# A change to a kernel

A Trainium2 kernel in raw Bass. Each change is traced through the code before it is run; then its result is given, and at the end why.

## The inputs

From the reference program:

~~~python
kernel_name = 'mk_adj_resnorm_d4_adj_r2_c228e2'
~~~

The reference program's inputs, by name, type and shape:

~~~text
x: float32 [4096, 64]
adj: int32 [4096, 4096]
L0_gnn_entity_embs: float32 [4096, 64]
L0_gnn_W: float32 [64, 64]
L0_gnn_a: float32 [128, 1]
L1_gnn_W: float32 [64, 64]
L1_gnn_a: float32 [128, 1]
L2_gnn_a: float32 [128, 1]
L3_gnn_a: float32 [128, 1]
~~~

## The kernel

This version passes the check below. Parts that the changes do not touch are left out, as marked.

~~~python
import math
from contextlib import ExitStack
import concourse.bass as bass
from concourse import mybir
ALU = mybir.AluOpType
ACT = mybir.ActivationFunctionType
AX = mybir.AxisListType
F32 = mybir.dt.float32
BF16 = mybir.dt.bfloat16
U8 = mybir.dt.uint8
I32 = mybir.dt.int32
U16 = mybir.dt.uint16
F8 = mybir.dt.float8e4
RMAX = bass.bass_isa.ReduceOp.max
P = 128
# ... lines 16 to 18 left out
EPS = 1e-5
MAX_BOUND = 32.0
STEP = 270 / 16
KS = 32
LEVEL = 13.5
RANGE = 500.0
MAX_SQUARES = 1e8
GUARD = 39.75
TOP = 10.0
W_TOP = 60.0
# ... lines 29 to 37 stand in the diff
TURN_FROM = (2, 0, -2)
EMPTY_AFTER = (3, 2, 0)
# ... lines 40 to 47 stand in the diff
LAG = 7
SUMS_AT, TURN_AT, TURNED_AT = 8, 10, 12
MAGIC = float(0x5F3759DF)
def build(nc, x, adj, ent, W0, a0, W1, a1, a2, a3, out):
    N, F = x.shape
    NB = N // P
    SB = 4
    NS = NB // SB
    CW = SB * P
# ... lines 57 to 61 left out
    LAYERS = 4
    HALF = N // 2
    TR = 4
    MR = 4
    STEPS = 2 * (LAYERS - 1)
    HB = NB // 2
    NT = NB // SB
    ctx = ExitStack()
    with ctx:
        def sb(name, shape, dt):
            return ctx.enter_context(nc.sbuf_tensor(name, shape, dt))
# ... lines 73 to 77 left out
        agg = sb("agg", [P, NB, F1], F32)
        tmp = sb("tmp", [P, NB, F1], F32)
# ... lines 80 to 84 left out
        acol = sb("acol", [F, LAYERS, 2], F32)
        arep = sb("arep", [F, 2 * LAYERS, P], F32)
        wt = sb("wt", [F, 2, F], F32)
        wrow = sb("wrow", [P, LAYERS, 2, F], F32)
# ... lines 89 to 91 left out
        scol = sb("scol", [P, NB], F32)
        dcol = sb("dcol", [P, NB], F32)
        ycol = sb("ycol", [P, NB], F32)
        st = sb("st", [P, 8, NB], F32)
        ext = sb("ext", [P, 4], F32)
        exta = sb("exta", [P, 4], F32)
        drow = sb("drow", [P, N], F32)
        nat = sb("nat", [P, 2, SB, N], BF16)
# ... lines 100 to 106 stand in the diff
        numF = sb("numF", [P, 2 * CW], F32)
        bins = sb("bins", [P, CW], BF16)
        both = sb("both", [KS, CW], BF16)
        fold = sb("fold", [P, F], F32)
        foldb = sb("foldb", [P, KS], BF16)
        onesb = sb("onesb", [KS, P], BF16)
        pick4 = sb("pick4", [P, 1], F32)
# ... lines 114 to 123 left out
        fst = sb("fst", [P, 10, NB], F32)
        bound = sb("bound", [P, 6, LAYERS - 1], F32)
        eps = sb("eps", [P, 1], F32)
        dless = sb("dless", [P, NB], F32)
        wcol = sb("wcol", [P, NB], F32)
# ... lines 129 to 150 left out
        NW = [nat[:, 0, k].bitcast(F32).rearrange("p (q t) -> p t q", t=2 * NT) for k in range(SB)]
        M = [stg[:, m].rearrange("p b i -> p (b i)") for m in range(2)]
        MW = [M[m].bitcast(U16).rearrange("p (t i) -> p t i", t=NT) for m in range(2)]
        M8 = [M[m].bitcast(F8).rearrange("p (t i k) -> p t i k", t=NT, k=SB) for m in range(2)]
        mring = [M[u // 2][:, HALF * SB * (u % 2):HALF * SB * (u % 2 + 1)] for u in range(MR)]
        mtile = [mring[u].bitcast(F8).rearrange("p (i k) -> p i k", k=SB) for u in range(MR)]
        Wall = ctx.enter_context(nc.psum_tensor("Wall", [P, RING * 512], F32))
        Rall = ctx.enter_context(nc.psum_tensor("Rall", [P, 2 * 512], F32))
# ... lines 159 to 163 left out
        Qw = Rall[:, 0:2 * F].rearrange("p (t f) -> p t f", f=F)
        Qs = Rall[:, 512:640].rearrange("p (k b) -> p k b", b=HB)
# ... lines 166 to 183 left out
        mask_t = maskT.rearrange("p (t i) -> p t i", t=NT)
# ... lines 185 to 188 left out
        L = [path | {n: sem(f"{n}_{l}") for n in (
            "ext_ready", "ext_all", "elu_in", "elu_out", "left", "go") + tuple(
                f"landed{i}" for i in range(2))} for l in range(LAYERS)]
        Z = {n: sem("z_" + n) for n in (
            "ext_ready", "ext_all", "squares", "squares_all", "zeroed", "w_ready", "lev_ready", "cols_ready",
            "values_ready", "ind_ready", "x_kept", "s_turned", "s_out", "s_rows", "warep_ok", "xt_mm", "xt_ok", "row_mm", "row_ok", "binned", "turned", "evacuated", "counted",
            "bins", "folded", "levels", "x_ok", "e_full", "t_used", "num_ok", "nat_mm", "agg_ok",
            "y_full", "stored0", "stored1", "adj0", "adj1", "adj2", "adj3", "left", "go", "x_again")}
# ... lines 197 to 203 stand in the diff
            return 1 if l == 0 else (l + 1) % 2
        def res(l):
            return 0 if l == 0 else (l + 1) % 2
        def dst(l):
            return 0 if l == 0 else l % 2
        DVE_B = tuple(b for b in range(NB) if b not in POOL_B)
        ND, NP = len(DVE_B), len(POOL_B)
        def made(g, b):
            return g * ND + sum(1 for m in DVE_B if m < b), g * NP + sum(1 for m in POOL_B if m < b)
        def number(d, blocks):
            return d // len(blocks) * NB + blocks[d % len(blocks)]
        def parts(f):
            return f // 2, f % 2
# ... lines 217 to 229 left out
        def _(sp):
# ... lines 231 to 251 left out
            def mask_load(n):
                g, t = n // NT, n % NT
                at = HALF * SB * (g % 2)
                sp.dma_start(mring[n % MR], mask_t[:, t, at:at + HALF * SB]).then_inc(C[f"mask{n % MR}"], 16)
            def out_rows(f):
                half = f % 2
                sp.wait_ge(C["r_turned"], f + 1)
                for q in range(4):
                    sp.dma_start(row_q[q, HB * half:HB * half + HB, :],
                                 rT[32 * q + HB * half:32 * q + HB * half + HB, :]).then_inc(C["r_out"], 16)
            def in_rows(f):
                i = slice(HALF * (f % 2), HALF * (f % 2) + HALF)
                sp.wait_ge(C["r_out"], 16 * 4 * (f + 1))
                sp.dma_start(drow[:, i], rowD[i].partition_broadcast(P)).then_inc(C["rows"], 16)
            def fast():
                sp.wait_ge(Z["stored1"], 16 * NS // 2)
                sp.wait_ge(Z["y_full"], NB * NS)
                for n in range(2, STEPS * NT):
                    if n >= MR:
                        d, q = made((n - MR) // NT, (n - MR) % NT * SB + SB)
                        sp.wait_ge(C["tiles"], d)
# ... lines 273 to 281 stand in the diff
                    sp.wait_ge(C[f"mask{u}"], 16)
                sp.wait_ge(C["rows"], 16)
                sp.wait_ge(Z["stored1"], 16 * NS // 2)
                sp.wait_ge(Z["left"], 4)
                sp.dma_start(h[0][:, :, 0:F], x_v).then_inc(Z["x_again"], 16)
                sp.dma_start(h[1][:, :, 0:F], ent_v).then_inc(Z["x_again"], 16)
                sp.wait_ge(Z["x_again"], 32)
                sp.drain().then_inc(Z["go"], 1)
                for l in range(LAYERS):
                    general(l)
                    clear(l)
            for s in range(NS):
                sp.wait_ge(Z["evacuated"], 2 * SB * (s + 1))
                sp.dma_start(mask_t[:, :, CW * SB * s:CW * SB * (s + 1)],
                             M[s % 2].rearrange("p (t i) -> p t i", t=NT)).then_inc(Z[f"stored{s % 2}"], 16)
                if s == 1:
# ... lines 298 to 300 left out
                    i = slice(2 * CW, N)
# ... lines 302 to 312 left out
            for half in range(2):
                sp.wait_ge(C["half_out"], half + 1)
                b = slice(HB * half, HB * half + HB)
                sp.dma_start(out_v[:, b], h[dst(LAYERS - 1)][:, b, 0:F]).then_inc(out_ready, 16)
            sp.wait_ge(out_ready, 32)
        @block.gpsimd
        def _(pool):
# ... lines 320 to 350 left out
            def others():
                for l in range(LAYERS):
# ... lines 353 to 355 left out
                    if l + 1 < LAYERS:
# ... lines 357 to 362 left out
            pool.wait_ge(Z["squares"], 1)
# ... lines 364 to 375 left out
            def larger(g, b):
                half, par = g % 2, (1 + g // 2) % 2
                q = made(g, b)[1]
                if b == POOL_B[0]:
                    pool.wait_ge(C["rows"], 16 * (g + 1))
                    pool.wait_ge(C["q_ready"], g // 2 * 2 + 1)
                if b == min(m for m in POOL_B if m >= HB):
                    pool.wait_ge(C["q_ready"], g // 2 * 2 + 2)
                if q < TR:
                    pool.wait_ge(Z["t_used"], NT * NS - TR + q + 1)
                else:
                    pool.wait_ge(C["used"], number(q - TR, POOL_B) + 1)
                nc.gpsimd.tensor_scalar(TP[:, q % TR, :], drow[:, HALF * half:HALF * half + HALF],
                                        BIG, qcol[:, par, b:b + 1], ALU.min, ALU.max).then_inc(C["p_max"], 1)
            def masked(g, b):
                n, q = (g * NB + b) // SB, made(g, b)[1]
                pool.wait_ge(C[f"mask{n % MR}"], 16 * (n // MR + 1))
                pool.wait_ge(C["p_max"], q + 1)
                nc.gpsimd.tensor_tensor(TP[:, q % TR, :], TP[:, q % TR, :], mtile[n % MR][:, :, b % SB],
                                        ALU.mult).then_inc(C["ptiles"], 1)
            def fast():
                for g in range(STEPS):
                    larger(g, POOL_B[0])
                    for m in range(NP):
                        if m + 1 < NP:
                            larger(g, POOL_B[m + 1])
                        masked(g, POOL_B[m])
            branch(pool, fast, others)
        @block.tensor
        def _(pe):
# ... lines 406 to 422 left out
            def tile(g, b):
                values = VW[(1 + g // 2) % 2]
                if b % HB == 0:
                    pe.wait_ge(C["vw_ready"], (g // 2) * 2 + 1 + b // HB)
                d, q = made(g, b)
                if b in POOL_B:
                    pe.wait_ge(C["ptiles"], q + 1)
                    t = TP[:, q % TR, :]
                else:
                    pe.wait_ge(C["tiles"], d + 1)
                    t = T[:, d % TR, :]
                for c in range(SB):
                    a = F * (c % 2)
                    if b == 0 and g and a == 0:
                        pe.wait_ge(C["num_ok"], 2 * g - 1 + c // 2)
                    mm = nc.tensor.matmul(accp[c // 2][a:a + F, :], values[:, b, :],
                                          t[:, CW * c:CW * c + CW], start=(b == 0), stop=(b == NB - 1))
                mm.then_inc(C["used"], 1)
            def natural(g, p):
                e = 1 if 1 + g // 2 == 1 else 0
                if p == 0:
                    pe.wait_ge(C["num_ok"], 2 * g + 2)
                    pe.wait_ge(C["q_free"], g + 1)
                else:
                    pe.wait_ge(C["turned_ok"], 2 * g + 1)
                for c in range(2):
                    a = F * c
                    for k in range(SB):
                        at = CW * p + P * k
                        mm = nc.tensor.matmul(rowp[c][:, F1 * k:F1 * k + F1],
                                              numF[a:a + F, at:at + P], EF[a:a + F, e, :], start=True, stop=True)
                mm.then_inc(C["turned_mm"], 1)
# ... lines 455 to 465 stand in the diff
                for l in range(LAYERS):
                    pe.wait_ge(hready, l + 1)
                    general(l)
                    pe.drain().then_inc(L[l]["left"], 1)
                    if l + 1 < LAYERS:
                        pe.wait_ge(L[l]["go"], 1)
                        pe.drain()
            def general(l):
# ... lines 474 to 488 left out
                def turn(s, half, t, first=False):
                    if t == 0:
                        pe.wait_ge(S["binned"], s * SB + SB)
                    if not (first and t < RING):
# ... lines 493 to 509 left out
                def natural(s, bank):
                    pe.wait_ge(S["numt_ok"], s + 1)
                    for k in range(SB):
                        mm = nc.tensor.matmul(bank[:, F1 * k:F1 * k + F1], numT[:, P * k:P * k + P], e,
                                              start=True, stop=True)
                    mm.then_inc(S["nat_mm"], 1)
                def super_block(s, half, first=False, last=False):
                    for t in range(LAG, NB):
# ... lines 518 to 522 left out
                        if t == TURN_AT and not first:
                            natural(s - 1, rowp[0])
                        if t == PRODUCTS_AT and not last:
                            if not first:
# ... lines 527 to 542 left out
                for t in range(LAG):
                    turn(0, 0, t, first=True)
                    if t:
                        add_rows(0, 0, t - 1)
                super_block(0, 0, first=True)
# ... lines 548 to 551 left out
                natural(NS - 1, accp[0])
# ... lines 553 to 608 left out
            def sums0(s, t):
# ... lines 610 to 622 left out
                for k in range(SB):
                    mm = nc.tensor.matmul(den[32 * k:32 * k + 32, :], VD[:, SB * t + k, :], exps[:, n % 4, k, :],
                                          start=(t == 0), stop=(t == NT - 1))
                mm.then_inc(Z["t_used"], 1)
            def natural0(s):
                pe.wait_ge(Z["num_ok"], 2 * s + 2)
# ... lines 629 to 635 left out
            def first():
# ... lines 637 to 645 left out
                turns = {NT * s + k + TURN_FROM[min(s, 2)]: (s + 1, k) for s in range(NS - 1) for k in range(SB)}
                for s in range(NS):
                    more, at = s + 1 < NS, COUNT_AT[min(s, 2)]
                    for t in range(NT):
                        if NT * s + t in turns:
                            turn0(*turns[NT * s + t])
# ... lines 652 to 656 left out
                        if more and t == at:
                            count(s + 1)
                        if more and t == at + 1:
                            fold_bins(s + 1)
                        if more and t == at + 2:
                            levels(s + 1)
            first()
# ... lines 664 to 666 left out
        def _(act):
# ... lines 668 to 671 left out
            def colsums(l):
                S = L[l]
                act.wait_ge(S["cs_mm"], 1)
                nc.scalar.activation(colsum[:, :], accp[0][0:F1, 0:P], ACT.Copy).then_inc(S["cs_ok"], 1)
                act.wait_ge(S["mr_mm"], 1)
                nc.scalar.activation(meanrow[:, :], accp[0][:, 0:F1], ACT.Copy).then_inc(S["mr_ok"], 1)
            def blocks(half, one):
                for b in range(HB * half, HB * half + HB):
                    one(slice(b, b + 1))
            def negative_exp():
                B = slice(0, HB)
                act.wait_ge(C["recips"], 1)
                nc.scalar.activation(tmp[:, B, 0:F], tmp[:, B, 0:F], ACT.Exp)
                act.drain().then_inc(C["activated"], 1)
            def fill(g):
# ... lines 687 to 689 left out
                for m in range(2):
                    if g and m == 0:
                        act.wait_ge(C["row_free"], g)
                    if g and m == 1:
                        act.wait_ge(C["tiles"], ND * g)
                    at = HALF * (g % 2) + HALF // 2 * m
                    nc.scalar.activation(Wall[:, HALF // 2 * m:HALF // 2 * m + HALF // 2],
                                         drow[:, at:at + HALF // 2], ACT.Copy).then_inc(C["filled"], 1)
            def close(f):
                l, half = parts(f)
                B = slice(HB * half, HB * half + HB)
                A, below = agg[:, B, 0:F], tmp[:, B, 0:F]
                if l:
                    g = f - 2
                    act.wait_ge(C["used"], NB * (g + 1))
                    for b in range(2):
                        nc.scalar.activation(numF[:, CW * b:CW * b + CW], accp[b][:, :],
                                             ACT.Copy).then_inc(C["num_ok"], 1)
                if f == STEPS + 1:
                    return
                if l == 0:
                    act.wait_ge(Z["agg_ok"], NS)
                    nc.scalar.activation(Qa, A, ACT.Copy).then_inc(C["lifted"], 1)
                act.wait_ge(C["recips"], f + 1)
                if OUTPUT[l] == ELU:
                    nc.scalar.activation(below, A, ACT.Relu, scale=-1.0)
                    act.drain()
                    nc.scalar.activation(Qa, below, ACT.Exp, scale=-1.0)
# ... lines 718 to 743 stand in the diff
                normalise(f)
# ... lines 745 to 752 stand in the diff
                slope = SLOPE[l + 1]
                act.wait_ge(C["d_ready"], f + 1)
                nc.scalar.activation(qcol[:, (l + 1) % 2, B], dless[:, B], ACT.Exp, scale=1.0 - slope).then_inc(
                    C["q_ready"], 1)
                nc.scalar.activation(wcol[:, B], dless[:, B], ACT.Exp, scale=slope)
                act.drain().then_inc(C["w_ready"], 1)
            def row_weights(f):
                l, half = parts(f)
                B = slice(HB * half, HB * half + HB)
                act.wait_ge(C["s_ready"], f + 1)
                nc.scalar.activation(rcol[:, B], scol[:, B], ACT.Exp, scale=SLOPE[l + 1] - 1.0)
# ... lines 764 to 767 left out
            def fast():
                sums_out(NS - 1)
                natural_out(NS - 1)
                for f in range(1, STEPS + 2):
                    close(f)
                    if f < STEPS:
                        fill(f)
            def others():
                for l in range(LAYERS):
# ... lines 777 to 779 left out
                    if l + 1 < LAYERS:
                        act.wait_ge(L[l]["go"], 1)
                        act.drain()
            def exp_of_negative(l):
                S = L[l]
                if OUTPUT[l] == ELU:
                    act.wait_ge(S["elu_in"], 1)
                    nc.scalar.activation(tmp[:, :, 0:F], tmp[:, :, 0:F], ACT.Exp).then_inc(S["elu_out"], 1)
            def general(l):
                S = L[l]
                for c in range(N // CW):
                    act.wait_ge(S["drow_mm"], c + 1)
                    nc.scalar.activation(drow_b[:, SB * c:SB * c + SB, :],
                                         rowp[c % 2][:, :].rearrange("p (b j) -> p b j", b=SB), ACT.Copy).then_inc(
                        S["drow_ok"], 1)
                colsums(l)
                def save(s, half, use, t):
# ... lines 797 to 799 left out
                    nc.scalar.activation(stg[:, half, t, :], Wp[t % RING][:, :], ACT.Relu,
                                         bias=1.0).then_inc(S["saved"], CW // NB)
                def exponential(s, b):
                    act.wait_ge(S["u_full"], s * NB + b + 1)
                    nc.scalar.activation(U[:, b % URING, :], U[:, b % URING, :], ACT.Exp,
                                         bias=dcol[:, b:b + 1]).then_inc(S["p_full"], 1)
                def evacuate_rows(s, half):
                    act.wait_ge(S["rows_mm"], 2 * s + 1)
                    nc.scalar.activation(s2hi[:, half, :], rowp[0][0:65, :], ACT.Copy).then_inc(S["rows_ev"], 1)
                    nc.scalar.activation(s2rows[0:1, half, :], rowp[0][0:1, :], ACT.Copy).then_inc(S["rows_ev"], 1)
                    act.wait_ge(S["rows_mm"], 2 * s + 2)
                    nc.scalar.activation(xrow[:, half, :], rowp[1][:, :], ACT.Copy).then_inc(S["rows_ev"], 1)
                def sums(s, half):
                    act.wait_ge(S["acc_full"], s + 1)
                    nc.scalar.activation(numT[:, :], accp[half][0:F1, :], ACT.Copy).then_inc(S["numt_ok"], 1)
                def turned_sums(s, bank):
                    act.wait_ge(S["nat_mm"], s + 1)
                    nc.scalar.activation(agg[:, bass.ts(s, SB), :],
                                         bank[:, 0:SB * F1].rearrange("p (k f) -> p k f", k=SB),
                                         ACT.Copy).then_inc(S["agg_ok"], 1)
                def super_block(s, half, use, first=False, last=False):
                    for t in range(2, NB):
                        save(s, half, use, t)
                        exponential(s, t - 2)
                        if t == SUMS_AT and not first:
                            sums(s - 1, 1 - half)
                        if t == TURNED_AT and not first:
# ... lines 827 to 836 left out
                super_block(0, 0, 0, first=True)
# ... lines 838 to 843 left out
            def x_out(c):
                act.wait_ge(Z["xt_mm"], c + 1)
                nc.scalar.activation(xT[c % SB], Wp[c % 2][0:F, :], ACT.Copy).then_inc(Z["xt_ok"], 1)
            def s_row(c):
                act.wait_ge(Z["row_mm"], c + 1)
                cs = slice(CW * c, CW * c + CW)
                nc.scalar.activation(drow[:, cs], accp[c][:, :], ACT.Identity, scale=1.0 - SLOPE[0],
                                     bias=lev[:, 1:2]).then_inc(Z["row_ok"], 1)
            def powers(s, t):
                n = NT * s + t
                for k in range(SB):
                    b = SB * t + k
                    act.wait_ge(Z["y_full"], SB * n + k + 1)
                    e = nc.scalar.activation(exps[:, n % 4, k, :], exps[:, n % 4, k, :], ACT.Exp,
                                             bias=ycol[:, b:b + 1]).then_inc(Z["e_full"], 1)
            def evacuate0(s, k):
# ... lines 860 to 862 left out
                for m in range(2):
                    act.wait_ge(Z["turned"], 2 * (SB * s + k) + m + 1)
                    nc.scalar.activation(MW[s % 2][:, SB * m:SB * m + SB, 2 * P * k:2 * P * k + 2 * P],
                                         rowp[m][:, :].bitcast(U16).rearrange("p (t i) -> p t i", t=SB),
                                         ACT.Copy, scale=float(ONE)).then_inc(Z["evacuated"], 1)
            def none_above(s):
                act.wait_ge(Z["counted"], s + 1)
                nc.scalar.activation(bins[:, :], accp[1][:, :], ACT.Exp, scale=-64.0).then_inc(Z["bins"], 1)
            def none_in_both(s):
                act.wait_ge(Z["folded"], s + 1)
                nc.scalar.activation(both[:, :], accp[1][0:KS, :], ACT.Exp, scale=100.0, bias=lev[0:KS, 0:1],
                                     accum_out=empty[:, s:s + 1]).then_inc(Z["bins"], 1)
            def sums_out(s):
                if s:
                    act.wait_ge(Z["nat_mm"], s)
                act.wait_ge(Z["t_used"], NT * (s + 1))
                for m in range(2):
                    nc.scalar.activation(numF[:, CW * m:CW * m + CW], sums_of(s)[m][:, :],
                                         ACT.Copy).then_inc(Z["num_ok"], 1)
            def natural_out(s):
                act.wait_ge(Z["nat_mm"], s + 1)
                nc.scalar.activation(agg[:, SB * s:SB * s + SB, :], sums_of(s)[0][:, 0:SB * F1].rearrange(
                    "p (k f) -> p k f", k=SB), ACT.Copy).then_inc(Z["agg_ok"], 1)
            def first():
                act.wait_ge(setup_pe, 3)
                nc.scalar.activation(warep[:, :], Wp[3][0:F, P:2 * P], ACT.Copy).then_inc(Z["warep_ok"], 1)
# ... lines 889 to 891 left out
                act.drain().then_inc(Z["squares"], 1)
# ... lines 893 to 895 left out
                nc.scalar.activation(wcol[:, :], dcol[:, :], ACT.Exp, scale=SLOPE[0],
                                     bias=lev[:, 3:4]).then_inc(Z["w_ready"], 1)
# ... lines 898 to 904 left out
                for s in range(NS):
                    more, m = s + 1 < NS, min(s, 2)
# ... lines 907 to 928 left out
        def _(dve):
# ... lines 930 to 944 left out
            def rows_of(col, n):
                return col.unsqueeze(2).to_broadcast([P, n, F])
            def dots(l, t):
                node, col = ((h[res(l)], scol), (h[src(l)], dcol))[t]
                v.tensor_tensor(tmp[:, :, 0:F], node[:, :, 0:F],
                                wrow[:, l, t, :].unsqueeze(1).to_broadcast([P, NB, F]), ALU.mult)
                dve.drain()
                v.tensor_reduce(col[:, :], tmp[:, :, 0:F], AX.X, ALU.add)
                dve.drain()
            def column_scores(l):
                dots(l, 1)
                v.tensor_reduce(ext[:, 0:1], dcol[:, :], AX.X, ALU.max)
                v.tensor_reduce(ext[:, 1:2], dcol[:, :], AX.X, ALU.min, negate=True)
# ... lines 958 to 970 left out
            v.tensor_scalar(identf[:], count_row[:, :], base[:, 0:1], lane[:, 0:1], ALU.subtract, ALU.is_equal)
            dve.drain().then_inc(setup_dve, 1)
            v.memset(eps[:], EPS)
# ... lines 974 to 977 left out
            def replicate(n, to):
                v.tensor_tensor(arep[:, n:to, :], onesf[0:F, :].unsqueeze(1).to_broadcast([F, to - n, P]),
                                acol[:, :, :].rearrange("f l t -> f (l t)")[:, n:to].unsqueeze(2).to_broadcast(
# ... lines 981 to 986 left out
            v.tensor_reduce(pick4[:, :], identf[:, :].rearrange("p (q r) -> p q r", r=32)[:, :, 0], AX.X, ALU.add)
            dve.drain()
            dve.wait_ge(setup_pe, 2)
            v.tensor_copy(wrow[:, 0, 1, :], Wp[2][:, 0:F])
# ... lines 991 to 993 left out
            v.tensor_tensor(tmp[:, :, 0:F], ent_t, wrow[:, 0, 1, :].unsqueeze(1).to_broadcast([P, NB, F]), ALU.mult)
            dve.drain()
            v.tensor_reduce(dcol[:, :], tmp[:, :, 0:F], AX.X, ALU.add)
            dve.drain()
            v.tensor_reduce(ext[:, 0:1], dcol[:, :], AX.X, ALU.max)
            v.tensor_reduce(ext[:, 1:2], dcol[:, :], AX.X, ALU.min, negate=True)
# ... lines 1000 to 1014 left out
            def more_weights(part):
                if part == 0:
                    dve.wait_ge(loaded, 16 * 4)
                    replicate(2, 2 * LAYERS)
                    dve.wait_ge(setup_pe, 4)
                    v.tensor_copy(wt[:, 1, :], Wp[3][0:F, 0:F])
                    for q in range(2):
                        v.tensor_scalar(MT[:, F * q:F * q + F - 1], identf[0:F, 0:F - 1], identf[0:F, F - 1:F], None,
                                        ALU.subtract)
                        v.memset(MT[:, F * q + F - 1:F * q + F], 0.0)
                    dve.drain().then_inc(setup_dve, 1)
                    return
                dve.wait_ge(setup_pe, 5)
                v.tensor_copy(wrow[:, :, :, :].rearrange("p l t f -> p (l t f)"), Wp[2][:, :])
                v.tensor_copy(EF[:, :, 0:F], Wp[3][:, 0:2 * F].rearrange("p (m f) -> p m f", m=2))
# ... lines 1030 to 1036 stand in the diff
                dve.drain()
                v.tensor_reduce(bound[:, 1, :], tmp[:, 0:LAYERS - 1, 0:F], AX.X, ALU.add)
                dve.drain()
                v.tensor_scalar(bound[:, 2, :], bound[:, 1, :], 1e-30, None, ALU.add)
                dve.drain()
                rsqrt(bound[:, 3, :], bound[:, 2, :], bound[:, 4, :])
                v.scalar_tensor_tensor(out=bound[:, 0, :], in0=bound[:, 1, :], scalar=1.01 * F ** 0.5,
                                       in1=bound[:, 3, :], op0=ALU.mult, op1=ALU.mult)
                dve.drain()
                v.tensor_reduce(bound[:, 5, 0:1], bound[:, 0, :], AX.X, ALU.max)
# ... lines 1047 to 1052 left out
            def first_invert():
                B = slice(0, HB)
                dve.wait_ge(Z["agg_ok"], SB)
                v.reciprocal(fst[:, 0, B], agg[:, B, F:F1].rearrange("p b o -> p (b o)"))
                dve.drain()
                A = agg[:, B, 0:F]
                v.tensor_tensor(A, A, rows_of(fst[:, 0, B], HB), ALU.mult)
                dve.drain()
                v.tensor_tensor(A, A, h[res(0)][:, B, 0:F], ALU.add)
                dve.drain()
                v.tensor_scalar(tmp[:, B, 0:F], A, 0.0, None, ALU.min)
                dve.drain().then_inc(C["recips"], 1)
            def first_add_up():
                B = slice(0, HB)
                A, Z, H = agg[:, B, 0:F], tmp[:, B, 0:F], h[res(0)][:, B, 0:F]
                dve.wait_ge(C["activated"], 1)
                v.scalar_tensor_tensor(out=A, in0=A, scalar=0.0, in1=Z, op0=ALU.max, op1=ALU.add)
                dve.drain()
                v.scalar_tensor_tensor(out=A, in0=A, scalar=-1.0, in1=H, op0=ALU.add, op1=ALU.add)
                dve.drain()
                v.tensor_reduce(fst[:, 2, B], A, AX.X, ALU.add)
                dve.drain()
                v.tensor_scalar(fst[:, 3, B], fst[:, 2, B], -1.0 / F, None, ALU.mult)
                dve.drain().then_inc(C["summed"], 1)
            def invert(f, p):
                l, half = parts(f)
                if l == 0:
                    B = slice(HB, NB)
                    if p == 0:
                        dve.wait_ge(Z["agg_ok"], NS)
                        v.reciprocal(fst[:, 0, B], agg[:, B, F:F1].rearrange("p b o -> p (b o)"))
                        dve.drain()
                        dve.wait_ge(C["lifted"], 1)
                        v.tensor_tensor(Qa, Qa, rows_of(fst[:, 0, B], HB), ALU.mult)
                        dve.drain()
                    else:
                        v.tensor_tensor(agg[:, B, 0:F], Qa, h[res(0)][:, B, 0:F], ALU.add)
# ... lines 1090 to 1092 left out
                b = slice(HB * half + 2 * SB * p, HB * half + 2 * SB * p + 2 * SB)
                r = fst[:, 0, b].rearrange("p (c k) -> p c k", c=2)
                n = Qn[:, :, 0:SB * F1].rearrange("p c (k f) -> p c k f", f=F1)
                dve.wait_ge(C["turned_mm"], 2 * g + p + 1)
                v.reciprocal(r, n[:, :, :, F])
                dve.drain()
                v.tensor_tensor(agg[:, b, 0:F].rearrange("p (c k) f -> p c k f", c=2), n[:, :, :, 0:F],
                                r.unsqueeze(3).to_broadcast([P, 2, SB, F]), ALU.mult)
                dve.drain().then_inc(C["turned_ok"], 1)
                if p:
                    dve.drain().then_inc(C["recips"], 1)
            def add_up(f):
                l, half = parts(f)
                B = slice(HB * half, HB * half + HB)
                A, H = agg[:, B, 0:F], h[res(l)][:, B, 0:F]
                dve.wait_ge(C["activated"], f + 1)
                if f > 2:
                    dve.wait_ge(C["normed"], f - 2)
                if OUTPUT[l] == ELU:
                    v.scalar_tensor_tensor(out=Qa, in0=A, scalar=0.0, in1=Qa, op0=ALU.max, op1=ALU.add)
                    dve.drain()
                    v.scalar_tensor_tensor(out=A, in0=Qa, scalar=-1.0, in1=H, op0=ALU.add, op1=ALU.add)
                elif OUTPUT[l] == RELU:
# ... lines 1116 to 1140 stand in the diff
                dve.drain()
                v.scalar_tensor_tensor(out=t, in0=x, scalar=-0.5, in1=fst[:, 6, B], op0=ALU.mult, op1=ALU.mult)
# ... lines 1143 to 1165 stand in the diff
            def value_weights(f):
                l, half = parts(f)
# ... lines 1168 to 1175 stand in the diff
                A, H = agg[:, B, 0:F], h[res(LAYERS - 1)][:, B, 0:F]
                dve.wait_ge(C["normed"], STEPS - 1)
                v.scalar_tensor_tensor(out=A, in0=A, scalar=0.0, in1=H, op0=ALU.max, op1=ALU.add)
                dve.drain()
                v.tensor_reduce(fst[:, 2, B], A, AX.X, ALU.add)
                dve.drain()
                v.tensor_scalar(fst[:, 3, B], fst[:, 2, B], -1.0 / F, None, ALU.mult)
                dve.drain()
            def half_score(f, t, col):
                l, half = parts(f)
                B = slice(HB * half, HB * half + HB)
                v.tensor_tensor(tmp[:, B, 0:F], h[dst(l)][:, B, 0:F],
                                wrow[:, l + 1, t, :].unsqueeze(1).to_broadcast([P, HB, F]), ALU.mult)
                dve.drain()
                v.tensor_reduce(col[:, B], tmp[:, B, 0:F], AX.X, ALU.add)
                dve.drain()
            def columns(f):
                l, half = parts(f)
                B = slice(HB * half, HB * half + HB)
                half_score(f, 1, dless)
                v.tensor_scalar(dless[:, B], dless[:, B], bound[:, 0, l:l + 1], None, ALU.subtract)
                dve.drain().then_inc(C["d_ready"], 1)
            def row_scores(f):
                l, half = parts(f)
                B = slice(HB * half, HB * half + HB)
                half_score(f, 0, scol)
                v.tensor_scalar(scol[:, B], scol[:, B], bound[:, 0, l:l + 1], 0.0, ALU.add, ALU.max)
                dve.drain().then_inc(C["s_ready"], 1)
# ... lines 1204 to 1211 left out
            def center(f):
                l, half = parts(f)
                B = slice(HB * half, HB * half + HB)
                A, Z = agg[:, B, 0:F], tmp[:, B, 0:F]
                v.tensor_tensor(A, A, rows_of(fst[:, 3, B], HB), ALU.add)
                dve.drain()
                v.tensor_tensor(Z, A, A, ALU.mult)
                dve.drain()
                v.tensor_reduce(fst[:, 4, B], Z, AX.X, ALU.add)
                dve.drain()
                v.tensor_scalar(fst[:, 5, B], fst[:, 4, B], 1.0 / F, EPS, ALU.mult, ALU.add)
                dve.drain()
            def norm(f):
                l, half = parts(f)
                B = slice(HB * half, HB * half + HB)
                A, Z = agg[:, B, 0:F], tmp[:, B, 0:F]
                rsqrt(fst[:, 7, B], fst[:, 5, B], fst[:, 6, B])
                v.tensor_tensor(h[dst(l)][:, B, 0:F], A, rows_of(fst[:, 7, B], HB), ALU.mult)
# ... lines 1230 to 1234 left out
            def tile(g, b):
                half, par = g % 2, (1 + g // 2) % 2
                n, d = (g * NB + b) // SB, made(g, b)[0]
                if b == min(m for m in DVE_B if m >= b // SB * SB):
                    dve.wait_ge(C[f"mask{n % MR}"], 16 * (n // MR + 1))
                if d >= TR:
                    dve.wait_ge(C["used"], number(d - TR, DVE_B) + 1)
                ends = b in (DVE_B[0], DVE_B[-1])
                for m in range(2 if ends else 1):
                    i = slice(HALF // 2 * m, HALF // 2 * m + HALF // 2) if ends else slice(0, HALF)
                    if b == DVE_B[0]:
                        dve.wait_ge(C["filled"], 2 * g + m + 1)
                    e = v.scalar_tensor_tensor(
                        out=T[:, d % TR, i], in0=Wall[:, i], scalar=qcol[:, par, b:b + 1],
                        in1=mtile[n % MR][:, i, b % SB], op0=ALU.max, op1=ALU.mult)
                    if b == DVE_B[-1] and m == 0:
                        e.then_inc(C["row_free"], 1)
# ... lines 1252 to 1258 stand in the diff
                        dve.wait_ge(C["q_ready"], g // 2 * 2 + 1)
                    if b == HB:
# ... lines 1261 to 1279 stand in the diff
                    step(g)
                for p in range(2):
                    invert(STEPS + 1, p)
                last_add_up()
                for stage in (center, norm):
                    stage(STEPS + 1)
                dve.drain().then_inc(C["half_out"], 1)
            def general(l):
                S = L[l]
                slope = SLOPE[l]
                for c in range(NB // SB):
                    if c >= SB:
                        dve.wait_ge(S["drow_mm"], c - SB + 1)
                    v.tensor_tensor(diag[:, c % SB], identf[:, :].unsqueeze(1).to_broadcast([P, SB, P]),
                                    dcol[:, SB * c:SB * c + SB].unsqueeze(2).to_broadcast([P, SB, P]),
# ... lines 1295 to 1305 left out
                def row_max(half, k, c):
                    dve.drain()
                    v.tensor_tensor_reduce(junk[:, :], drow[:, CHUNK * c:CHUNK * c + CHUNK],
                                           nat[:, half, k, CHUNK * c:CHUNK * c + CHUNK], 1.0, -3.0e38,
                                           ALU.subtract, ALU.max,
                                           rmax[:, k, c:c + 1])
                def row_terms(s):
                    dve.drain()
                    v.tensor_reduce(sm[:, 0, :], rmax[:, :, :], AX.X, ALU.max)
# ... lines 1315 to 1317 left out
                    sc = scol[:, bass.ts(s, SB)]
# ... lines 1319 to 1323 left out
                    v.scalar_tensor_tensor(out=sm[:, 4, :], in0=sc, scalar=slope, in1=sm[:, 3, :],
                                           op0=ALU.mult, op1=ALU.subtract)
                    v.tensor_scalar(sm[:, 5, :], sc, 1.0 - slope, None, ALU.mult)
                    dve.drain()
                    v.tensor_tensor(diag[:, 0:2].rearrange("p q k j -> p (q k) j"),
                                    identf[:, :].unsqueeze(1).to_broadcast([P, 2 * SB, P]),
                                    sm[:, 4:6, :].rearrange("p q k -> p (q k)").unsqueeze(2).to_broadcast(
                                        [P, 2 * SB, P]), ALU.mult).then_inc(S["diag_ok"], 1)
                def split(s, half):
                    dve.wait_ge(S["rows_ev"], 3 * s + 2)
                    v.tensor_tensor(s2r[:, :], rowp[0][0:65, :], s2hi[:, half, :], ALU.subtract)
# ... lines 1335 to 1339 left out
                    v.tensor_tensor(s2rows[64:65, half, :], s2r[64:65, :], s2mid[64:65, :], ALU.subtract)
                    dve.drain().then_inc(S["rows_ok"], 1)
                def super_block(s, half, use, last=False):
                    for t in range(NB):
# ... lines 1344 to 1349 left out
                        k, at = t // 6, t % 6
                        if k < SB and at == 0:
                            binarise(1 - half, k, use * (16 * SB) + 16 * SB)
                        if k < SB and at in (2, 4):
                            row_max(1 - half, k, at // 2 - 1)
# ... lines 1355 to 1369 left out
            def output(l, B):
# ... lines 1371 to 1382 left out
                A = agg[:, B, 0:F]
                Z = tmp[:, B, 0:F]
                H = h[res(l)][:, B, 0:F]
# ... lines 1386 to 1417 left out
                if l == LAYERS - 1:
                    dve.drain().then_inc(C["half_out"], 2)
# ... lines 1420 to 1477 left out
            def thresholds():
                v.tensor_tensor(IND[:, :, :], qcol[:, 0, :].unsqueeze(2).to_broadcast([P, NB, KS]),
                                steps[:, :].unsqueeze(1).to_broadcast([P, NB, KS]), ALU.is_ge).then_inc(
# ... lines 1481 to 1510 left out
            def first():
# ... lines 1512 to 1519 left out
                dve.wait_ge(Z["squares"], 1)
# ... lines 1521 to 1539 left out
def kernel(**inputs):
# ... lines 1541 to 1551 left out
    res = nc.dram_tensor("out_dram", shape, _mybir.dt.float32, kind="ExternalOutput").ap()
# ... lines 1553 to 1555 left out
~~~

## The check

Each version is built for the chip and then run in the instruction-level simulator with its race detector on. The run must end, and the outputs must be finite and agree with the reference within bounds. A version can fail by a data race, a semaphore race, a deadlock, NaN or inf, wrong values, a read of memory that it has not written, or a refusal by the build. The simulator fills memory that was never written with NaN and refuses most reads of bytes that still belong to an earlier tile.

## Change 1, to the kernel above

~~~diff
--- before.py
+++ after.py
@@ -29,9 +29,9 @@
 LOW = 120.0
 MASK = 1.0
 ONE = 56
-POOL_B = (2, 6, 9, 13, 16, 20, 23, 27, 30)
+POOL_B = (3, 6, 9, 12, 15, 18, 21, 24, 27, 30)
 BIG = 3.0e38
-STAGES_AT = ((7, 8, 11, 12, 15, 17, 19), (7, 8, 11, 12, 15, 17, 19))
+STAGES_AT = ((2, 4, 5, 7, 8, 10, 11, 13, 17), (2, 4, 6, 8, 10, 12, 13, 15, 18))
 FILL_AT = 6
 FIRST_AT = (((5, 5), 0), ((6, 1), 1), ((6, 2), 2), ((6, 3), 3), ((6, 5), 4), ((6, 6), 5), ((7, 1), 7), ((7, 5), 6))
 NEGATIVE_AT = (6, 0)
@@ -40,8 +40,8 @@
 COUNT_AT = (5, 3, 1)
 NONE_AT = (7, 7, 5)
 BOTH_AT = (7, 7, 6)
-NATURAL_AT = (1, 2)
-ROWS_OUT_AT, ROWS_IN_AT = 4, 5
+NATURAL_AT = (0, 1)
+ROWS_AT = 4
 TERMS_AT, PRODUCTS_AT, EVACUATE_AT, SPLIT_AT = 24, 28, 29, 29
 LAGS = (7,) * 10 + (6,) * 4 + (5,) * 14 + (6, 6, 7, 7)
 LAST_LAGS = (7,) * 10 + (6,) * 4 + (5,) * 4 + (4,) * 14
@@ -100,7 +100,6 @@
         ring = sb("ring", [P, 4 * SB * CW], F32)
         rmax = sb("rmax", [P, SB, NCH], F32)
         sm = sb("sm", [P, 8, SB], F32)
-        wsum = sb("wsum", [P, LAYERS, 2], F32)
         rT = sb("rT", [P, NB], F32)
         diag = sb("diag", [P, 4, SB, P], F32)
         stg = sb("stg", [P, 2, NB, CW], U8)
@@ -197,7 +196,7 @@
         C = {n: sem(n) for n in (
             "choice", "recips", "summed", "scaled", "activated", "squared", "normed",
             "d_ready", "q_ready", "w_ready", "vw_ready", "s_ready", "r_ready", "r_turned", "r_out", "rows",
-            "tiles", "ptiles", "p_max", "used", "lifted", "w_lifted", "q_free", "v_ready", "filled", "row_free", "num_ok", "turned_mm", "turned_ok", "half_out") + tuple(
+            "tiles", "ptiles", "p_max", "used", "lifted", "w_lifted", "added", "squares", "var_ready", "q_free", "v_ready", "filled", "row_free", "num_ok", "turned_mm", "turned_ok", "half_out") + tuple(
                 f"mask{i}" for i in range(MR))}
         block = ctx.enter_context(nc.Block())
         def src(l):
@@ -273,9 +272,8 @@
                         sp.wait_ge(C["ptiles"], q)
                     mask_load(n)
                     f = (n - MR) // NT + 1
-                    if f < STEPS and n % NT == (MR + ROWS_OUT_AT) % NT and n >= MR:
+                    if f < STEPS and n % NT == (MR + ROWS_AT) % NT and n >= MR:
                         out_rows(f)
-                    if f < STEPS and n % NT == (MR + ROWS_IN_AT) % NT and n >= MR:
                         in_rows(f)
             def others():
                 for u in range(2):
@@ -455,11 +453,11 @@
             def fast():
                 for g in range(STEPS):
                     for b in range(NB):
+                        if g and b in NATURAL_AT:
+                            natural(g - 1, NATURAL_AT.index(b))
                         tile(g, b)
                         if g == 0 and b == 1:
                             natural0(NS - 1)
-                        if g and b in NATURAL_AT:
-                            natural(g - 1, NATURAL_AT.index(b))
                 for p in range(2):
                     natural(STEPS - 1, p)
             def others():
@@ -718,26 +716,26 @@
                 else:
                     nc.scalar.activation(Qa, A, ACT.Copy)
                 act.drain().then_inc(C["activated"], 1)
-                act.wait_ge(C["summed"], f + 1)
+                act.wait_ge(C["added"], f)
                 if l < LAYERS - 1:
                     nc.scalar.activation(Qw, wrow[:, l + 1, :, :], ACT.Copy).then_inc(C["w_lifted"], 1)
-                blocks(half, lambda b: nc.scalar.activation(h[dst(l)][:, b, 0:F], agg[:, b, 0:F], ACT.Square,
-                                                            bias=fst[:, 3, b], accum_out=fst[:, 4, b]))
-                act.drain()
+                act.wait_ge(C["summed"], f + 1)
+                nc.scalar.activation(h[dst(l)][:, B, 0:F], A, ACT.Square)
+                act.drain().then_inc(C["squares"], 1)
+                act.wait_ge(C["var_ready"], f)
                 nc.scalar.activation(fst[:, 6, B], fst[:, 4, B], ACT.Ln, scale=1.0 / F, bias=eps[:, 0:1])
                 act.drain()
                 nc.scalar.activation(Qs[:, 0, :], fst[:, 6, B], ACT.Exp, scale=-0.5)
                 nc.scalar.activation(fst[:, 7, B], fst[:, 6, B], ACT.Exp, scale=-0.5)
                 act.drain().then_inc(C["squared"], 1)
                 if l == LAYERS - 1:
-                    act.wait_ge(C["scaled"], f)
                     normalise(f)
                     act.drain().then_inc(C["half_out"], 1)
                     return
                 column_weights(f)
                 act.wait_ge(C["v_ready"], f)
                 blocks(half, lambda b: nc.scalar.activation(VW[(l + 1) % 2][:, b, 0:F - 1], agg[:, b, 0:F - 1],
-                                                            ACT.Identity, scale=fst[:, 5, b], bias=fst[:, 6, b]))
+                                                            ACT.Copy, scale=fst[:, 5, b]))
                 nc.scalar.activation(VW[(l + 1) % 2][:, B, F - 1:F], wcol[:, B].unsqueeze(2), ACT.Copy)
                 act.drain().then_inc(C["vw_ready"], 1)
                 row_weights(f)
@@ -745,8 +743,9 @@
                 act.drain().then_inc(C["normed"], 1)
             def normalise(f):
                 l, half = parts(f)
-                blocks(half, lambda b: nc.scalar.activation(h[dst(l)][:, b, 0:F], agg[:, b, 0:F], ACT.Identity,
-                                                            scale=fst[:, 7, b], bias=fst[:, 8, b]))
+                act.wait_ge(C["scaled"], f)
+                blocks(half, lambda b: nc.scalar.activation(h[dst(l)][:, b, 0:F], agg[:, b, 0:F], ACT.Copy,
+                                                            scale=fst[:, 7, b]))
             def column_weights(f):
                 l, half = parts(f)
                 B = slice(HB * half, HB * half + HB)
@@ -1030,7 +1029,6 @@
                 for m in range(2):
                     v.tensor_tensor(EF[:, m, F:F1], identf[:, F - 1:F], identf[:, P - 1:P], ALU.add)
                 dve.drain().then_inc(setup_dve, 1)
-                v.tensor_reduce(wsum[:, :, :], wrow[:, :, :, :], AX.X, ALU.add)
                 bound_rows()
             def bound_rows():
                 v.tensor_tensor(tmp[:, 0:LAYERS - 1, 0:F], wrow[:, 1:LAYERS, 1, :], wrow[:, 1:LAYERS, 1, :], ALU.mult)
@@ -1116,25 +1114,38 @@
                     v.scalar_tensor_tensor(out=A, in0=Qa, scalar=0.0, in1=H, op0=ALU.max, op1=ALU.add)
                 else:
                     v.tensor_tensor(A, Qa, H, ALU.add)
-                dve.drain()
+                dve.drain().then_inc(C["added"], 1)
                 v.tensor_reduce(Qs[:, 1, :], A, AX.X, ALU.add)
                 dve.drain()
-                v.tensor_scalar(fst[:, 3, B], Qs[:, 1, :], -1.0 / F, None, ALU.mult)
+                v.tensor_scalar(Qs[:, 2, :], Qs[:, 1, :], -1.0 / F, None, ALU.mult)
+                dve.drain()
+            def weighted(f, t, col):
+                l, half = parts(f)
+                B = slice(HB * half, HB * half + HB)
+                v.tensor_tensor(tmp[:, B, 0:F], agg[:, B, 0:F],
+                                Qw[:, t, :].unsqueeze(1).to_broadcast([P, HB, F]), ALU.mult)
+                dve.drain()
+                v.tensor_reduce(col, tmp[:, B, 0:F], AX.X, ALU.add)
+                dve.drain()
+            def centered(f):
+                l, half = parts(f)
+                B = slice(HB * half, HB * half + HB)
+                A = agg[:, B, 0:F]
+                v.tensor_tensor(A, A, rows_of(Qs[:, 2, :], HB), ALU.add)
                 dve.drain().then_inc(C["summed"], 1)
-            def scores(f):
+                if l < LAYERS - 1:
+                    dve.wait_ge(C["w_lifted"], f)
+                    weighted(f, 1, fst[:, 1, B])
+            def variances(f):
                 l, half = parts(f)
                 B = slice(HB * half, HB * half + HB)
-                dve.wait_ge(C["w_lifted"], f)
-                for t, col in ((1, fst[:, 1, B]), (0, fst[:, 9, B])):
-                    v.tensor_tensor(tmp[:, B, 0:F], agg[:, B, 0:F],
-                                    Qw[:, t, :].unsqueeze(1).to_broadcast([P, HB, F]), ALU.mult)
-                    dve.drain()
-                    v.tensor_reduce(col, tmp[:, B, 0:F], AX.X, ALU.add)
-                    dve.drain()
+                dve.wait_ge(C["squares"], f)
+                v.tensor_reduce(fst[:, 4, B], h[dst(l)][:, B, 0:F], AX.X, ALU.add)
+                dve.drain().then_inc(C["var_ready"], 1)
             def deviations(f):
                 l, half = parts(f)
                 B = slice(HB * half, HB * half + HB)
-                y, t, u, w, m, x = (Qs[:, k, :] for k in (0, 1, 2, 3, 4, 5))
+                y, t, u, x = (Qs[:, k, :] for k in (0, 1, 2, 3))
                 dve.wait_ge(C["squared"], f)
                 v.tensor_scalar(x, fst[:, 4, B], 1.0 / F, EPS, ALU.mult, ALU.add)
                 v.tensor_tensor(fst[:, 6, B], y, fst[:, 7, B], ALU.mult)
@@ -1143,23 +1154,12 @@
                 dve.drain()
                 v.scalar_tensor_tensor(out=y, in0=t, scalar=1.5, in1=fst[:, 7, B], op0=ALU.add, op1=ALU.mult)
                 dve.drain()
-                v.tensor_tensor(m, y, fst[:, 3, B], ALU.mult)
                 if l < LAYERS - 1:
                     v.tensor_tensor(u, y, fst[:, 1, B], ALU.mult)
-                    v.tensor_tensor(w, y, fst[:, 9, B], ALU.mult)
                     dve.drain()
-                    v.tensor_scalar(dless[:, B], m, wsum[:, l + 1, 1:2], bound[:, 0, l:l + 1], ALU.mult, ALU.subtract)
-                    v.tensor_scalar(scol[:, B], m, wsum[:, l + 1, 0:1], bound[:, 0, l:l + 1], ALU.mult, ALU.add)
-                    dve.drain()
-                    v.tensor_tensor(dless[:, B], u, dless[:, B], ALU.add)
+                    v.tensor_scalar(dless[:, B], u, bound[:, 0, l:l + 1], None, ALU.subtract)
                     dve.drain().then_inc(C["d_ready"], 1)
-                    v.tensor_tensor(w, w, scol[:, B], ALU.add)
-                    dve.drain()
-                    v.tensor_scalar(scol[:, B], w, 0.0, None, ALU.max)
-                    dve.drain().then_inc(C["s_ready"], 1)
-                dve.drain()
                 v.tensor_copy(fst[:, 7, B], y)
-                v.tensor_copy(fst[:, 8, B], m)
                 dve.drain().then_inc(C["scaled"], 1)
                 if l == LAYERS - 1:
                     dve.drain().then_inc(C["q_free"], 1)
@@ -1168,8 +1168,15 @@
                 B = slice(HB * half, HB * half + HB)
                 dve.wait_ge(C["w_ready"], f + 1)
                 v.tensor_tensor(fst[:, 5, B], Qs[:, 0, :], wcol[:, B], ALU.mult)
-                v.tensor_tensor(fst[:, 6, B], Qs[:, 4, :], wcol[:, B], ALU.mult)
                 dve.drain().then_inc(C["v_ready"], 1)
+            def source_scores(f):
+                l, half = parts(f)
+                B = slice(HB * half, HB * half + HB)
+                weighted(f, 0, fst[:, 9, B])
+                v.tensor_tensor(Qs[:, 1, :], Qs[:, 0, :], fst[:, 9, B], ALU.mult)
+                dve.drain()
+                v.tensor_scalar(scol[:, B], Qs[:, 1, :], bound[:, 0, l:l + 1], 0.0, ALU.add, ALU.max)
+                dve.drain().then_inc(C["s_ready"], 1)
                 dve.drain().then_inc(C["q_free"], 1)
             def last_add_up():
                 B = slice(HB, NB)
@@ -1252,7 +1259,7 @@
                 e.then_inc(C["tiles"], 1)
             def step(g):
                 f = g + 1
-                first, second, third, fourth, fifth, sixth, seventh = STAGES_AT[g % 2]
+                at = STAGES_AT[g % 2]
                 more = f < STEPS
                 for b in range(NB):
                     if b == 0:
@@ -1261,19 +1268,23 @@
                         dve.wait_ge(C["q_ready"], g // 2 * 2 + 2)
                     if b in DVE_B:
                         tile(g, b)
-                    if b == first:
+                    if b == at[0]:
                         invert(f, 0)
-                    if b == second:
+                    if b == at[1]:
                         invert(f, 1)
-                    if b == third:
+                    if b == at[2]:
                         add_up(f)
-                    if b == fourth and more:
-                        scores(f)
-                    if b == fifth:
+                    if b == at[3]:
+                        centered(f)
+                    if b == at[4]:
+                        variances(f)
+                    if b == at[5]:
                         deviations(f)
-                    if b == sixth and more:
+                    if b == at[6] and more:
                         value_weights(f)
-                    if b == seventh and more:
+                    if b == at[7] and more:
+                        source_scores(f)
+                    if b == at[8] and more:
                         turn_rows(f)
             def fast():
                 for g in range(STEPS):
~~~

### Trace

1. The diff, in order.
 - `POOL_B` goes from 9 to 10 blocks, `STAGES_AT` from 7 to 9 stages, `NATURAL_AT` to (0, 1), and the two row constants become `ROWS_AT = 4`.
 - Tensor `wsum` goes.
 - Semaphores `added`, `squares`, `var_ready` are new in `C`.
 - SP issues `in_rows(f)` right after `out_rows(f)`.
 - PE runs `natural(g - 1, p)` before `tile(g, b)`.
 - ACT `close`: `w_lifted` is fed after `added`, there is one Square without accumulator, a new wait on `var_ready`, and Copy with a column scale for `VW` and `normalise`.
 - DVE: the mean is in `Qs[:, 2]`, `centered` changes `agg` in place, and `variances`, `source_scores` and a smaller `deviations` are new. `fst` columns 3, 6 and 8 lose roles.
 - `step` calls nine stages.

2. Sizes. N = NB * 128 and `HALF` fills `Wall`. `Qw = Rall[:, 0:2 * F]` is in Rall's first bank and `Qs = Rall[:, 512:640]` in its second. Qs has 8 rows if HB = 16. Rows 0 to 3 are used now, which fits. The definitions of `Qa`, `Qn` and `rowp` are left out. The `q_free` protocol suggests they share Rall, so that worst case is taken.

3. Block split. `DVE_B` = 0,1,2,4,5,7,8,10,11,13,14,16,17,19,20,22,23,25,26,28,29,31, so ND = 22 and NP = 10. Each group of four has a DVE block, so the `min(...)` for the mask wait exists. The ends are 0 and 31, both DVE. `made(g, 32)` gives 22 and 10 more, so SP's ring waits close. All counts come from ND and NP, and none is a constant.

4. New semaphore counts. `added` rises in `add_up(f)`, f = 1..6, and ACT waits `added >= f` in `close(f)`, f = 1..6 (f = 7 returns early). `squares` and `var_ready` rise once per f and are waited at f. `summed` is 1 from `first_add_up` plus one per `centered`, so `f + 1` holds. `w_lifted` rises for f = 1..5 and is waited only under `l < LAYERS - 1`. `scaled` reaches f in `deviations(f)`. Does `C["squares"]` clash with `Z["squares"]`? The latter is built as `"z_" + n`, so no.

5. Could ACT write `Qw` over a live `Qa`? The last read of Qa is in `add_up`, and `dve.drain().then_inc(C["added"], 1)` follows it. The old reads of `Qw` in `weighted(f - 1, 0)` precede it on DVE with drains. While ACT writes the first bank, DVE writes `Qs[:, 1]`, `Qs[:, 2]` in the second. The Trainium skill's PSUM page forbids two engines in one bank and quadrant at once; these are different banks. `weighted(f, 1)` reads Qw after `w_lifted`. Closed.

6. `Qs[:, 0]` from ACT: the write follows `var_ready`, and DVE's last access of Qs, the add in `centered`, is drained before `summed`. After `variances` DVE touches only Wall, masks, `qcol` and T until `deviations`, which waits `squared`. No overlap in that bank.

7. `agg` in place. ACT reads A for Square after `summed`, which follows the drained add. `VW` and `normalise` read it later, while DVE only reads it in `weighted`. The next write of that half is `invert(f + 2, 0)`, behind `turned_mm`, behind `num_ok` from `close(f + 2)`, behind ACT's drain for `normed` of `close(f)`. Closed.

8. `h[dst(l)]` as scratch for squares. For l = 0 dst equals res, so Square overwrites the residual. Its reader, `add_up` (through `H`), was drained before `summed`. `variances` waits `squares`. `normalise` overwrites the scratch only after `scaled`, which follows `variances` on DVE.

9. Arithmetic in `deviations`. x is var+eps in Qs 3, and t, u are Qs 1 and 2, the mean being already consumed. Each printed instruction has at most one PSUM tensor input: y with `fst[:, 7]`, x with `fst[:, 6]`, t with `fst[:, 7]`, u from y and `fst[:, 1]`. With centred data the score is y times the weighted sum, so the `wsum` and m terms vanish correctly. `fst[:, 7]` is copied from y after a drain on both branches. `source_scores` uses y times `fst[:, 9]`, plus bound, clipped at 0, matching the old form. `bias` disappears from VW since m is zero. In `value_weights` the old `Qs[:, 4]` use is gone with its writer.

10. Are removed columns still read? `fst[:, 3]` feeds `center`, but `last_add_up` and `first_add_up` write it themselves. `fst[:, 8]` has no printed reader left. Left-out lines cannot be judged. Copy with a per-partition scale: the ScalarE page allows scale as a `[128,1]` pointer, and `fst[:, 5, b]` with b a one-wide slice has that shape. The Trainium skill does not say Copy excludes it.

11. PE against `q_free`. `source_scores(f)` gives counts 1..5 and `deviations(6)` gives 6. `natural(g - 1, 0)` waits g: at g = 1 it needs `source_scores(1)`, at b = 13 of step 0. The tail `natural(5, 0)` needs 6. `source_scores` reads the last Qw and Qs before its increment, so PE cannot overwrite them.

12. Deadlock, step 2. PE does `natural(1, 0)`, `tile(2, 0)`, then `natural(1, 1)`, which waits `turned_ok >= 3` from `invert(3, 0)` at b = 2. DVE must first do blocks 0, 1, 2: d = 44, 45, 46, waiting for blocks 26, 28, 29 of step 1. These are done without PE passing `tile(2, 0)`. `invert(3, 1)` at b = 4 has d = 47 and waits for block 31 of step 1. `add_up` at 5 has d = 48 and waits for block 0 of step 2, already issued. No cycle. In odd steps the first two stages are also 2 and 4.

13. Step 0. `invert(1, 0)` at b = 2 waits `agg_ok` = NS, needing `natural0(NS - 1)` after `tile(0, 1)`; that needs only DVE tiles 0 and 1, already made. d = 0..3 need no `used`. `add_up(1)` after block 5 waits for block 0. Closed.

14. Pool lookahead: `larger(0, 18)` comes before `masked(0, 15)` and waits `q_ready >= 2`, which needs `deviations(1)` after b = 10. DVE block 10 is d = 7 and needs block 4 used, so PE needs only pool block 3. `masked(0, 3)` and later ones through 12 come before that wait. For g = 2, `q_ready >= 4` has the same shape with d = 51 and block 4 of step 2. DVE's own wait at b = 16 comes after stage 10. `vw_ready` for PE's block 16 needs `value_weights` at 11. No cycle.

15. SP: n % 8 == 0 gives n = 8, 16, ..., 40, f = 1..5. At n = 8 it waits tiles through block 20 of step 0, then `r_turned >= 2` from `turn_rows(1)` at b = 17; masks for that step are loaded. `in_rows` waits `r_out` 64 * (f + 1), as before. The drow half it overwrites belonged to step f - 2, whose Pool and ACT readers finished before tiles and ptiles of step f - 1. Delaying mask 9 harms nothing, since step 1 needs rows anyway.

16. The last layer half f = 6: `added` 6, `summed` 7, `squares` 6, `var_ready` 6, `squared` 6, `scaled` 6, then `half_out`. Stages with `more` are skipped. The final half waits `normed >= 5`, reached by `close(5)`.

17. Weighing: no fault is found. The riskiest new access is ACT's early write of `Qw` into Rall, closed by `dve.drain().then_inc(C["added"], 1)` behind the last Qa read. Next is the early `natural` on PE, closed by the `q_free` count and by blocks 0 to 4 needing only step 1 tiles. Remaining doubt lies in left-out lines such as `turn_rows` and Copy with a column scale. The forecast is a pass.

Verdict before the run: it passes the check (chance of passing: 84 in 100).

### Result

The version passed the check. It also gave the right result on a Trainium2 chip.

## Why change 1 passed

A near version failed with a data race:

~~~text
PsumBankConflict: PSUM bank conflict (core 0): Activation WRITE(Rall) and the earlier DVE WRITE(Rall) both use PSUM bank 5, partitions 0-31, and nothing orders them: the earlier instruction is DVE instruction #392 and engine Activation is only synchronized with DVE instructions through #390.
Prior Instruction I-14812 : DVE TensorScalarPtr out=[dt.float32@Rall_set+560:[[1024, 128], [1, 16]]] in=[dt.float32@fst_set+144:[[320, 128], [1, 16]], 0.015625, 0.00001] op0=AluOpType.mult reverse0=False op1=AluOpType.add reverse1=False apply_transpose=False is_tensor_scalar_addr=False is_scalar_tensor_tensor=False is_tensor_tensor_scan=False negate_second_output=False 
[cut]
~~~

From that version to this one:

~~~diff
--- before.py
+++ after.py
@@ -1147,6 +1147,6 @@
                 B = slice(HB * half, HB * half + HB)
                 y, t, u, x = (Qs[:, k, :] for k in (0, 1, 2, 3))
+                dve.wait_ge(C["squared"], f)
                 v.tensor_scalar(x, fst[:, 4, B], 1.0 / F, EPS, ALU.mult, ALU.add)
-                dve.wait_ge(C["squared"], f)
                 v.tensor_tensor(fst[:, 6, B], y, fst[:, 7, B], ALU.mult)
                 dve.drain()
~~~

The place that most easily breaks is the bank of `Rall` that holds `Qs`. After `var_ready`, ACT writes `Qs[:, 0, :]` with `ACT.Exp`. In `deviations`, DVE writes `x`, which is `Qs[:, 3, :]`. The columns differ but the bank is the same. The PSUM page states the deciding rule: two engines may not be in one bank and quadrant at once, whatever the address. `dve.wait_ge(C["squared"], f)` stands before the `v.tensor_scalar(x, ...)`. ACT raises `squared` only after `act.drain()`, so both engines are kept apart.

The near version had that wait one instruction later, after the write of `x`. Its message names that write: `Rall_set+560` is 512 + 3 * 16, with `0.015625` and `0.00001` as 1/64 and EPS. The input `fst_set+144` is 4 * 32 + 16, so `fst[:, 4]` for the second half. ACT was synchronised only through DVE #390, while the write is #392. The message does not print the ACT instruction; it is likely the `Exp` into `Qs[:, 0, :]`. The data for `x` was ready early, because DVE itself had written and drained `fst[:, 4]` in `variances`, but the bank was not free. On the other side, ACT's `Exp` follows `var_ready`, which DVE raises after its drained accesses of `Qs` in `add_up` and `centered`.

The trace in hindsight. The forecast was right. Step 6 decided it: it took the ACT write of `Qs[:, 0]` and held `deviations` behind `squared`, the very wait whose position failed in the near version. Step 17 ranked the early `Qw` write as riskiest instead, though the near run broke at the `Qs` write.

Step 15 is false in "tiles through block 20 of step 0": `made(0, 20)` counts blocks below 20, which is 14 DVE tiles, the last being block 19. The conclusion stands.

Steps 2 and 5 assumed a placement of `Qa` that is left out. Step 10 was open on `ACT.Copy` with a column scale; the pass in the simulator and the right result on the chip settle that use.

To carry over. When a change moves small intermediates of DVE and ACT into one PSUM bank, check that the wait on the other engine stands before the first access of that bank, even one that touches different columns and whose input is already ready.
